# A change to a kernel

A Trainium2 kernel in raw Bass. Each change is traced through the code before it is run; then its result is given, and at the end why.

## The inputs

From the reference program:

~~~python
kernel_name = 'mk_conv_attn_hybrid_d2_conv_nchw256_r2_53d833'
~~~

The reference program's inputs, by name, type and shape:

~~~text
x: float32 [4, 128, 32, 32]
L0_conv_theta_w: float32 [64, 128]
L0_conv_phi_w: float32 [64, 128]
L0_conv_proj_w: float32 [128, 128]
L1_attn_Wk: float32 [128, 128]
L1_attn_bk: float32 [128]
L1_attn_Wq: float32 [128, 128]
L1_attn_bq: float32 [128]
L1_attn_Wv: float32 [128, 128]
L1_attn_bv: float32 [128]
L1_ffn_Wg: float32 [128, 8]
L1_ffn_bg: float32 [8]
L1_ffn_W1: float32 [8, 128, 512]
L1_ffn_b1: float32 [8, 512]
L1_ffn_W2: float32 [8, 512, 128]
L1_ffn_b2: float32 [8, 128]
~~~

## The kernel

This version passes the check below. Parts that the changes do not touch are left out, as marked.

~~~python
import math
from contextlib import ExitStack
import concourse.bass as bass
from concourse import mybir
F32 = mybir.dt.float32
# ... lines 6 to 11 stand in the diff
AX = mybir.AxisListType
P = 128
B = 4
S = 1024
T = S // P
TT = B * T
PAIRS = T // 2
# ... lines 19 to 22 left out
WS = 64.0
HALF = 512
VW = P + 1
CST = 128.0
RK = 0.5 ** (1.0 / 3.0)
TOP = 2.0 ** 15
E = 8
HID = 512
HC = HID // P
TR = 2 * P
CAP = TT * P + TR
CT = CAP // TR
MT = TT
FIRST = 8
SECOND = 8
THIRD = (2 * TT - E) // 2 - FIRST - SECOND
WHOLE = FIRST + SECOND + THIRD
HALVES = 2 * TT + E - 1 - 2 * WHOLE
REST = HALVES + HALVES % 2
# ... lines 42 to 48 stand in the diff
    ds = bass.ds
    with ExitStack() as ctx:
        def sb(name, shape, dt):
            return ctx.enter_context(nc.sbuf_tensor(name, shape, dt))
        def ps(name, shape, dt=F32):
            return ctx.enter_context(nc.psum_tensor(name, shape, dt))
        def sem(name):
            return ctx.enter_context(nc.semaphore(name))
        X = sb("X", [P, B, S], F32)
        X16 = sb("X16", [P, 2, S], F16)
# ... lines 59 to 65 stand in the diff
        VL = sb("VL", [P, 4, T, P], F16)
        EH = sb("EH", [P, 2, T, S], F16)
        EL = sb("EL", [P, 2, T, S], F16)
        E32 = sb("E32", [P, 2, S], F32)
        mx = sb("mx", [P, T], F32)
        mx16 = sb("mx16", [P, 2, PAIRS], F16)
        ident16 = sb("ident16", [P, P], F16)
        ident32 = sb("ident32", [P, P], F32)
        ones16 = sb("ones16", [P, P], F16)
        B2 = sb("B2", [P, P], F16)
        B232 = sb("B232", [P, P], F32)
        pick = sb("pick", [P, E, P], F16)
        W32 = sb("W32", [P, 5, P], F32)
        W16 = sb("W16", [P, 2, 3, 2, P], F16)
# ... lines 80 to 86 stand in the diff
        lnc = sb("lnc", [P, 2], F32)
        lnv = sb("lnv", [P, 2], F32)
# ... lines 89 to 97 left out
        WG16 = sb("WG16", [P, 2, E], F16)
# ... lines 99 to 101 left out
        topf = sb("topf", [P, 2, T], F32)
# ... lines 103 to 108 left out
        picked = sb("picked", [P, E, T], F16)
        tri = sb("tri", [P, P], F16)
# ... lines 111 to 116 left out
        posi = sb("posi", [P, 2, B * T], U32)
        gap = sb("gap", [P, B, T], F32)
# ... lines 119 to 127 stand in the diff
        half_ends = sb("half_ends", [P, MT], F32)
        iotaj = sb("iotaj", [P, max(REST, THIRD)], F32)
# ... lines 130 to 145 left out
        tabf = sb("tabf", [P, 2, WHOLE + REST], F32)
        tabi = sb("tabi", [P, 2, WHOLE + REST], I32)
        padrow = sb("padrow", [P, E], I32)
        ones16f = sb("ones16f", [P, 2 * E], F32)
        W1H = sb("W1H", [P, E * HID], F16)
        W1L = sb("W1L", [P, E * HID], F16)
        QK0 = QK[:].rearrange("p a b c -> p (a b c)")
        W2HL = QK0[:, 0:8 * S].rearrange("p (g k d) -> p g k d", g=E * HC, k=2)
# ... lines 154 to 161 stand in the diff
               for t in (EL0, QK0[:, 8 * S:]) for b in range(t.shape[1] // (2 * TR))]
        yid = sb("yid", [P, Y_BUFS, 2], U32)
        VL0 = VL[:].rearrange("p a t c -> p (a t c)")
# ... lines 165 to 172 stand in the diff
        PR = ps("PR", [P, 2, HALF])
        GR = PV[:, 1, 0:3 * P]
# ... lines 175 to 183 left out
        vecs = sem("vecs")
# ... lines 185 to 188 left out
        w1_in = sem("w1_in")
        w1_row_in = sem("w1_row_in")
        w1_zeroed = sem("w1_zeroed")
# ... lines 192 to 223 left out
        iotas = sem("iotas")
        tri_zero = sem("tri_zero")
        wexp_in = sem("wexp_in")
        wexp_scaled = sem("wexp_scaled")
# ... lines 228 to 234 left out
        scattered = [sem(f"scattered{c}") for c in range(B)]
# ... lines 236 to 242 left out
        pad_done = sem("pad_done")
        pad_static = sem("pad_static")
# ... lines 245 to 250 stand in the diff
        hl_ready = sem("hl_ready")
        y_full = sem("y_full")
# ... lines 253 to 308 left out
        def rows_half(h):
            return MX[:, h * HALF:(h + 1) * HALF].bitcast(F16)
# ... lines 311 to 331 left out
        def loads_of(j):
            return sum(16 if k < WHOLE else 16 * len(halves(k)) for k in range(j % IN_BUFS, j + 1, IN_BUFS))
        block = ctx.enter_context(nc.Block())
        @block.sync
        def _(sp):
# ... lines 337 to 341 left out
            for j, (w, bias) in enumerate(((Wq, bq), (Wk, bk), (Wv, bv))):
                sp.dma_start(W32[:, 2 + j, :], w).then_inc(b_in, 16)
                sp.dma_start(W0b[:, j, :], w[0, :].partition_broadcast(P)).then_inc(b_in, 16)
            sp.dma_start(Wg32[:], Wg).then_inc(g_in, 16)
            sp.dma_start(Wg0b[:], Wg[0, :].partition_broadcast(P)).then_inc(g_in, 16)
# ... lines 347 to 352 left out
                sp.dma_start(B232[r:r + E, :], b2).then_inc(b2_in, 16)
            def row(m, h):
# ... lines 355 to 369 stand in the diff
                    sp.dma_start(Xw.rearrange("p (e c d) -> p e c d", e=E, c=HC),
                                 W2.rearrange("e (c h) d -> h e c d", c=HC)).then_inc(wexp_in, 16)
                row(m, 0)
# ... lines 373 to 379 stand in the diff
                if m == 1:
# ... lines 381 to 399 stand in the diff
                    k = listed_at(j, q)
                    r = sp.value_load(tabi[0:1, 0, k:k + 1], min_val=0, max_val=2 * E * CT + E - 1)
                    sp.dma_start(tin[:, b, q], zbuf[ds(r * P, P), :]).then_inc(tin_full[b], 16)
            H = T // 2
            def load_outputs(k, first, n):
                y_rows = ybuf[2 * P * first:2 * P * (first + n), :].rearrange("(t p s) c -> p t s c", p=P, s=2)
# ... lines 406 to 411 left out
            def written(tiles_):
                for b in range(Y_BUFS):
# ... lines 414 to 420 stand in the diff
            for j in range(FIRST):
                load_tile(j)
            sp.wait_ge(table_ready, 4)
            sp.wait_ge(scattered[2], 16 * 2 * T)
# ... lines 425 to 432 stand in the diff
                load_tile(j)
# ... lines 434 to 446 left out
        def _(pool):
            nc.gpsimd.memset(ident32[:], 0.0).then_inc(zero_ready, 1)
            pool.wait_ge(zero_ready, 1)
            nc.gpsimd.affine_select(out=ident32[:], in_=ident32[:], compare_op=ALU.not_equal, fill=1.0, base=0,
                                    pattern=[[-1, P]], channel_multiplier=1).then_inc(zero_ready, 1)
# ... lines 452 to 461 stand in the diff
            iot(iotaj[:], [[1, max(REST, THIRD)]], base=0, **kw).then_inc(iotas, 1)
            iot(ecap[:], [[CAP, E]], base=0, **kw).then_inc(iotas, 1)
            iot(ecapt[:], [[CT, E]], base=0, **kw).then_inc(iotas, 1)
            iot(ecaph[:], [[2 * CT, E]], base=0, **kw).then_inc(iotas, 1)
            iot(start[:], [[CAP, E]], base=0, **kw).then_inc(iotas, 1)
            nc.gpsimd.memset(restart[:], 1.0).then_inc(iotas, 1)
# ... lines 468 to 474 stand in the diff
            nc.gpsimd.memset(QK[0:CE, :, 1, :], 0.0).then_inc(preset, 1)
# ... lines 476 to 478 left out
            nc.gpsimd.memset(ZZ[:, :, 0:1], CST).then_inc(preset, 1)
            nc.gpsimd.memset(ZZ[:, :, P:P + 1], 0.0).then_inc(preset, 1)
# ... lines 481 to 487 left out
            def scatter(first, n):
                for k in range(first, first + n):
# ... lines 490 to 496 stand in the diff
            for s in STEPS:
# ... lines 498 to 501 left out
                def normalise(a_, i):
                    n = i + (PAIRS * a_ + 1)
                    t = ds(i * 2 + T * (a_ % B), 2)
                    k = ds(i * 2, 2)
# ... lines 506 to 512 left out
                    nc.gpsimd.tensor_tensor(ZZ[:, t, 1:P], ZC[:, :, 1:P], wide(rstd[:, a_ % 2, k], 1), ALU.mult)
                    nc.gpsimd.tensor_tensor(Z[:, :, 1:P], ZC[:, :, 1:P], wide(rstd[:, a_ % 2, k], 1), ALU.mult).then_inc(zh_ready, 1)
                def split_last(i):
                    pool.wait_ge(z_ready, i + 1)
                    t = T * (a % B) + 2 * i
                    nc.gpsimd.tensor_tensor(ZZ[:, t:t + 2, P + 1:2 * P], (Z, ZC)[i % 2][:, :, 1:P], ZZ[:, t:t + 2, 1:P],
                                            ALU.subtract).then_inc(z_split, 1)
                def split(a_, i):
                    pool.wait_ge(zh_ready, i + (PAIRS * a_ + 1))
                    t = ds(i * 2 + T * (a_ % B), 2)
                    nc.gpsimd.tensor_tensor(ZZ[:, t, P + 1:2 * P], Z[:, :, 1:P], ZZ[:, t, 1:P], ALU.subtract) \
                        .then_inc(z_split, 1)
                def e_low(w, i):
                    pool.wait_ge(sc_free, second_half(i + PAIRS * w, 1) + 2)
                    c = slice(HALF, S)
                    nc.gpsimd.tensor_tensor(EL[:, w % 2, ds(i * 2, 2), c], E32h[1], EH[:, w % 2, ds(i * 2, 2), c],
                                            ALU.subtract).then_inc(e32_free[1], 1)
                def e_low_first(i):
                    pool.wait_ge(sc_free, (2 if isinstance(i, int) and i == 0 else first_half(i, 1)) + 2)
                    c = slice(0, HALF)
                    nc.gpsimd.tensor_tensor(EL[:, 0, ds(i * 2, 2), c], E32h[0], EH[:, 0, ds(i * 2, 2), c],
# ... lines 534 to 541 left out
                    if late is not None:
                        e_low(*late)
# ... lines 544 to 552 stand in the diff
                                                ALU.subtract).then_inc(w1_augmented, 1)
                    pair(0, before)
                    if s == 2:
                        pool.wait_ge(w1_in, 32)
# ... lines 557 to 587 left out
            def put(j):
                b = j % Y_BUFS
                pool.wait_ge(y_ready, j + 1)
                for q in halves(j):
                    nc.gpsimd.indirect_dma_start(
                        out=ybuf, out_offset=bass.IndirectOffsetOnAxis(ap=yid[:, b, q:q + 1], axis=0),
                        in_=y32[b][:, q, :], in_offset=None).then_inc(y_out[b], 16)
# ... lines 595 to 597 left out
        def _(pe):
# ... lines 599 to 604 left out
            for s in STEPS:
# ... lines 606 to 616 left out
                def transposes(i):
# ... lines 618 to 621 left out
                    for h in range(2):
                        for q in range(2):
                            t = i * 2 + (T * (v % B) + q)
                            at = h * 256 + q * P
                            last = mm(o_[:, at:at + P], ZZ[:, ds(t, 1), h * P:(h + 1) * P], ident16[:], True, True)
# ... lines 627 to 629 left out
                def values(i, v=v):
# ... lines 631 to 635 left out
                    for q in range(2):
                        c = i * 256 + q * P
                        o_ = o[:, q * P:(q + 1) * P]
                        mm(o_, xh[:, ds(c, P)], W16[:, lay, 2, 0, :], True, False)
                        mm(o_, xh[:, ds(c, P)], W16[:, lay, 2, 1, :], False, False)
                        last = mm(o_, xl[:, ds(c, P)], W16[:, lay, 2, 0, :], False, True)
                    last.then_inc(pr_full[bank], 1)
                def projected(name, i, v=v):
# ... lines 644 to 647 left out
                    mm(o_, W16[:, lay, j, 0, :], xh[:, ds(i * 256, 256)], True, False)
# ... lines 649 to 900 left out
            FT = [PR[:, h, :].bitcast(F16) for h in range(2)]
            def rows_T(j):
                pe.wait_ge(tin_full[j % IN_BUFS], loads_of(j))
                if j >= 2:
                    pe.wait_ge(zt_ready, j - 1)
# ... lines 906 to 918 left out
            def hidden(j):
# ... lines 920 to 922 left out
                pe.wait_ge(zt_ready, j + 1)
                if j >= 2:
                    pe.wait_ge(hl_ready, j - 1)
                for q in (None,) if j < WHOLE else halves(j):
                    e = expert(j, q)
                    r = slice(0, TR) if q is None else slice(q * P, (q + 1) * P)
                    for c in range(HC):
                        o_ = WIDE[b][:, c * TR:(c + 1) * TR][:, r]
                        w = ds(e * HID + c * P, P)
                        mm(o_, W1H[:, w], zT[:, b, 0, r], True, False)
                        mm(o_, W1H[:, w], zT[:, b, 1, r], False, False)
                        last = mm(o_, W1L[:, w], zT[:, b, 0, r], False, True)
                last.then_inc(h_full, 1)
            def output(j):
# ... lines 937 to 940 left out
                for q in halves(j):
                    if q == 0 or j >= WHOLE:
                        e = expert(j, q)
                        both = [W2HL[:, ds(e * HC + c, 1), :, :] for c in range(HC)]
                        mine = pick[:, ds(e, 1), :]
                    o_ = MX[:, b * HALF + q * TR:b * HALF + (q + 1) * TR]
                    for c in range(HC):
                        k = slice(c * TR + q * P, c * TR + (q + 1) * P)
# ... lines 949 to 972 left out
            for j in range(2, NT):
                if j == FIRST:
                    pe.wait_ge(table_ready, 4)
                if j == FIRST + SECOND:
# ... lines 977 to 1003 left out
        def _(act):
            def cp(o, i_, scale=1.0):
                return nc.scalar.activation(o, i_, ACT.Copy, scale=scale)
            nc.scalar.preload_act_table_set("natural_log_exp_and_others")
            act.wait_ge(wt_full, 1)
            for j in range(2):
                for h in range(2):
                    cp(W16[:, 0, j, 0, CE * h:CE * h + CE], SC[:, 0, CE * j:CE * j + CE], WS)
            cp(W16[:, 0, 2, 0, :], SC[:, 0, P:2 * P], WS).then_inc(w_hi, 1)
            def later_weights():
                act.wait_ge(aug_full, 1)
                cp(WT32[:].rearrange("p a b -> p (a b)"), GR[:, 0:2 * P]).then_inc(aug_copied, 1)
                cp(W16[:, 1, 2, 0, :], W32[:, 4, :], WS)
                cp(WG16[:, 0, :], Wg32[:], WS).then_inc(w_hi, 1)
                act.wait_ge(b2_in, 32)
                act.wait_ge(b2_zeroed, 1)
                for r in (0, 32):
                    cp(B2[r:r + E, :], B232[r:r + E, :], WS).then_inc(b2_high, 1)
            def gram_high():
                act.wait_ge(gram_full, 1)
                cp(W16[:, 1, 0, 0, :], GR[:, 2 * P:3 * P], WS).then_inc(w_hi, 1)
            FT = [PR[:, h, 0:TR].bitcast(F16) for h in range(2)]
# ... lines 1026 to 1032 stand in the diff
                def high_x():
                    if v > 0:
# ... lines 1035 to 1037 left out
                    cp(X16h[:], X[:, v, :]).then_inc(x_hi, 1)
                def residual_stream(v, n):
                    act.wait_ge(mx_full, n)
                    cp(TOK[:, T * v:T * v + T, :], MX[:]).then_inc(mx_free, 1)
# ... lines 1042 to 1048 stand in the diff
                    o = X16 if v >= UNITS else QK[:, slot(v), 2:4, :]
                    cp(o[:, :, ds(i * 256, 256)], rows_product().rearrange("p (h c) -> p h c", h=2)) \
                        .then_inc(pr_free[bank], 1)
                def values(i, v=v):
                    bank, product_ = product(v, "values")
                    act.wait_ge(pr_full[bank], used(v, "values", i) + 1)
                    cp(VH[:, v % 4, ds(i * 2, 2), 0:P], product_, 1 / WS).then_inc(pr_high[bank], 1)
                def projected(name, i, v=v):
                    bank, product_ = product(v, name)
                    act.wait_ge(pr_full[bank], used(v, name, i) + 1)
                    c = ds(i * 256, 256)
                    if name == "queries":
                        cp(QH[:, slot(v), c], product_, 1 / WS).then_inc(pr_high[bank], 1)
                    else:
                        cp(KH[0:CE, slot(v), c], product_[0:CE, :], 1 / WS)
                        cp(KL[CE:P, slot(v), c], product_[CE:P, :], 1 / WS).then_inc(pr_high[bank], 1)
                def exponentials(x, i, p, h):
# ... lines 1066 to 1075 left out
                    nc.scalar.activation(EH[:, x % 2, ds(i * 2 + p, 1), c], SC[:, p, :], ACT.Exp, scale=sc) \
                        .then_inc(sc_free, 1)
                def rstds(a_, i):
                    k = i + (PAIRS * a_ + 1)
                    act.wait_ge(mv_ready, 2 * i + (T * a_ + 2))
                    nc.scalar.activation(lnv[:], mv[:, a_ % 2, ds(i * 2, 2), 1], ACT.Ln, bias=lnc[:, 0:1]) \
# ... lines 1082 to 1122 left out
                def normalise(a_, i):
# ... lines 1124 to 1126 left out
                    for q in range(2):
                        k = 2 * i + q
                        t = T * (a_ % B) + k
                        for o_ in ((Z, ZC)[n % 2][:, q, 1:P], ZZ[:, t, 1:P]):
# ... lines 1131 to 1133 left out
                def turned():
                    for h in range(2):
                        act.wait_ge(mx_full, n_mx + h + 1)
                        c = slice(h * HALF, (h + 1) * HALF)
                        cp(X16[:, :, c], rows_half(h).rearrange("p (k c) -> p k c", k=2)).then_inc(mx_free, 1)
                def second_weights(i):
                    act.wait_ge(wexp_in, 16)
                    g = slice(i * T, (i + 1) * T)
                    cp(W2HL[:, g, 0, :], Xg[:, g, :], WS).then_inc(wexp_scaled, 1)
# ... lines 1143 to 1185 left out
                def residual_half(w, h):
                    act.wait_ge(tok_full, 2 * (w - 1) + h + 1)
                    t = T * w + h * PAIRS
                    cp(TOK[:, t:t + PAIRS, :], PV[:, 1, :]).then_inc(tok_free, 1)
# ... lines 1190 to 1234 left out
            def gelu(j):
# ... lines 1236 to 1239 left out
                nc.scalar.activation(h_, h_, ACT.Gelu, scale=1 / WS).then_inc(h_ready, 1)
# ... lines 1241 to 1243 left out
                cp(high, h_).then_inc(hh_ready, 1)
# ... lines 1245 to 1251 left out
            def second_results(k):
                act.wait_ge(y_in[k], 16)
                for t in range(PAIRS * k, PAIRS * (k + 1)):
                    y = yin[t // T][:, t % T, 1, :]
                    last = cp(y, y, WT[:, 1, t:t + 1])
                last.then_inc(y_scaled, 1)
            def result(k):
                act.wait_ge(o_full, k + 1)
                c = slice(k % 2 * HALF, (k % 2 + 1) * HALF)
                cp(X[:, k // 2, c], WIDE[k // 2 % 2][:, c]).then_inc(o_ready, 1)
# ... lines 1262 to 1266 left out
            for k in range(2 * (B - 1) - 2, 2 * B):
                result(k)
# ... lines 1269 to 1282 stand in the diff
            nc.vector.memset(bases[:, 2 * E:], float(2 * E * CT))
            nc.vector.memset(rec[:], 0.0).then_inc(mx_free, 1)
# ... lines 1285 to 1288 left out
            nc.vector.memset(nt[:], 0.0).then_inc(pr_free[0], 1)
            nc.vector.memset(r0[:], 0.0).then_inc(pr_free[1], 1)
# ... lines 1291 to 1296 stand in the diff
                    w = W16[:, 0, j, :, CE * h:CE * h + CE]
                    nc.vector.scalar_tensor_tensor(out=w[:, 1, :], in0=SC[:, 0, CE * j:CE * j + CE], scalar=WS,
                                                   in1=w[:, 0, :], op0=ALU.mult, op1=ALU.subtract)
            nc.vector.scalar_tensor_tensor(out=W16[:, 0, 2, 1, :], in0=SC[:, 0, P:2 * P], scalar=WS,
                                           in1=W16[:, 0, 2, 0, :], op0=ALU.mult, op1=ALU.subtract).then_inc(w_ready, 1)
            def augment():
                dve.wait_ge(vecs, 2)
                dve.wait_ge(b_in, 16 * 9)
                nc.vector.scalar_tensor_tensor(out=W32[:, 2:5, :], in0=W0b[:], scalar=nvec[:, 0:1],
                                               in1=W32[:, 2:5, :], op0=ALU.mult, op1=ALU.add)
                dve.wait_ge(g_in, 48)
                nc.vector.scalar_tensor_tensor(out=Wg32[:], in0=Wg0b[:], scalar=nvec[:, 0:1], in1=Wg32[:],
                                               op0=ALU.mult, op1=ALU.add).then_inc(vecs, 1)
                dve.wait_ge(vecs, 3)
                nc.vector.tensor_scalar(Wg32[:], Wg32[:], svec[:, 0:1], None, ALU.mult)
                nc.vector.tensor_scalar(W32[:, 2:5, :], W32[:, 2:5, :], svec[:, 0:1], None, ALU.mult) \
                    .then_inc(augmented, 1)
            def later_weights():
                dve.wait_ge(w_hi, 3)
                for o, i_ in ((W16[:, 1, 0, :, :], GR[:, 2 * P:3 * P]), (W16[:, 1, 2, :, :], W32[:, 4, :])):
                    nc.vector.scalar_tensor_tensor(out=o[:, 1, :], in0=i_, scalar=WS, in1=o[:, 0, :], op0=ALU.mult,
                                                   op1=ALU.subtract).then_inc(w_ready, 1)
                nc.vector.scalar_tensor_tensor(out=WG16[:, 1, :], in0=Wg32[:], scalar=WS, in1=WG16[:, 0, :],
                                               op0=ALU.mult, op1=ALU.subtract).then_inc(w_ready, 1)
                dve.wait_ge(b2_high, 2)
                r = slice(32, 32 + E)
# ... lines 1323 to 1329 stand in the diff
                links += 1
                instruction.then_inc(chain, 1)
                dve.wait_ge(chain, links)
            def tops(c):
# ... lines 1334 to 1338 left out
                    nc.vector.max_index(topi[:, t, :], top[:, t, :], lg[:, t, :])
                nc.vector.tensor_tensor(gap[:, c, :], top[:, :, 1], top[:, :, 0], ALU.subtract).then_inc(gap_ready, 1)
# ... lines 1341 to 1347 stand in the diff
                link(last)
                nc.vector.tensor_tensor(picked[:], hot[:, 0], hot[:, 1], ALU.add).then_inc(picked_ready, 1)
            def weigh(part, t):
                dve.wait_ge(egap_ready, part)
                link(nc.vector.tensor_scalar(den[:, t], egap[:, t], 1.0, WS, ALU.add, ALU.mult))
                link(nc.vector.reciprocal(WT[:, 0, t], den[:, t]))
                link(nc.vector.tensor_tensor(WT[:, 1, t], egap[:, t], WT[:, 0, t], ALU.mult))
            def place(c):
# ... lines 1356 to 1359 left out
                link(nc.vector.tensor_tensor_scan(flat(befo), sums_[:, E * T - 1:2 * E * T - 1], flat(restart), 0.0,
                                                  ALU.add, ALU.mult))
                link(nc.vector.tensor_tensor(rank_base[:], befo[:], start[:].unsqueeze(2).to_broadcast([P, E, T]),
                                             ALU.add))
                nc.vector.tensor_tensor(flat(rows), sums_[:, 0:E * T], flat(rank_base), ALU.add)
                last = nc.vector.tensor_tensor(start[:], rank_base[:, :, T - 1],
                                               sums_[:, E * T:].rearrange("p (e t) -> p e t", e=E)[:, :, T - 1], ALU.add)
# ... lines 1367 to 1386 left out
            def segment_ends(segs):
                link(nc.vector.tensor_tensor_scan(ends[:, 0:segs], ones16f[:, 0:segs], tiles[:, 0:segs], 0.0, ALU.mult,
                                                  ALU.add))
# ... lines 1390 to 1398 left out
            def summed_past(at, n, segs):
                link(nc.vector.reduce_sum(tabf[:, 1, at:at + n], by_tile(past_at, n, segs), AX.X))
            def summed_jumps(at, n, segs):
                link(nc.vector.reduce_sum(tabf[:, 0, at:at + n], by_tile(jump_at, n, segs), AX.X))
            def listed(at, n, segs):
                j0 = slice(at, at + n)
                nc.vector.scalar_tensor_tensor(out=tabi[:, 0, j0], in0=tabf[:, 0, j0], scalar=bases[:, 0:1],
                                               in1=iotaj[:, 0:n], op0=ALU.add, op1=ALU.add).then_inc(table_ready, 1)
                if segs > E:
                    link(nc.vector.scalar_tensor_tensor(out=tabf[:, 1, j0], in0=by_tile(past_at, n, segs)[:, :, E - 1],
                                                        scalar=float(-E), in1=tabf[:, 1, j0], op0=ALU.mult,
                                                        op1=ALU.add))
                nc.vector.tensor_scalar(tabi[:, 1, j0], tabf[:, 1, j0], float(E - 1), None, ALU.min) \
                    .then_inc(table_ready, 1)
            def not_done(until_=takes[:, 0:E], k=0):
                link(nc.vector.tensor_tensor(bases[:, k:k + E], ecapt[:], done[:], ALU.add))
                link(nc.vector.tensor_tensor(tiles[:, k:k + E], until_, done[:], ALU.subtract))
            def taken(n, segs=E):
# ... lines 1417 to 1419 left out
                for k in range(0, segs, E):
                    link(nc.vector.tensor_tensor(done[:], done[:], takes[:, k:k + E], ALU.add))
            def third_tiles():
                link(nc.vector.tensor_tensor(until[:], touched_tiles[:], whole_tiles[:], ALU.min))
                not_done(until[:])
                link(nc.vector.tensor_tensor(bases[:, E:2 * E], ecapt[:], until[:], ALU.add))
                link(nc.vector.tensor_tensor(tiles[:, E:2 * E], whole_tiles[:], until[:], ALU.subtract))
            def last_halves():
                link(nc.vector.tensor_scalar(done[:], done[:], 2.0, None, ALU.mult))
                link(nc.vector.tensor_tensor(until[:], done[:], touched[:], ALU.max))
                link(nc.vector.tensor_tensor(bases[:, 0:E], ecaph[:], done[:], ALU.add))
                link(nc.vector.tensor_tensor(tiles[:, 0:E], until[:], done[:], ALU.subtract))
                link(nc.vector.tensor_tensor(bases[:, E:2 * E], ecaph[:], until[:], ALU.add))
                link(nc.vector.tensor_tensor(tiles[:, E:2 * E], total[:], until[:], ALU.subtract))
            for s in STEPS:
# ... lines 1435 to 1446 left out
                def values(i):
                    bank, product_ = product(v, "values")
                    dve.wait_ge(pr_high[bank], highs(v, "values", i) + 1)
                    low(VL[:, v % 4, ds(i * 2, 2), :], product_.rearrange("p (t c) -> p t c", c=P),
                        VH[:, v % 4, ds(i * 2, 2), 0:P]).then_inc(pr_free[bank], 1)
                def queries(i):
                    bank, product_ = product(v, "queries")
                    dve.wait_ge(pr_high[bank], highs(v, "queries", i) + 1)
                    c = ds(i * 256, 256)
                    r_ = slice(CE if v < B else 0, P)
                    low(QL[r_, slot(v), c], product_[r_, :], QH[r_, slot(v), c]).then_inc(pr_free[bank], 1)
                def keys(i):
                    bank, product_ = product(v, "keys")
                    dve.wait_ge(pr_high[bank], highs(v, "keys", i) + 1)
                    c = ds(i * 256, 256)
# ... lines 1462 to 1467 left out
                def scaled(h):
# ... lines 1469 to 1471 left out
                    nc.vector.tensor_scalar(mx16[:, h, :], mx[:, PAIRS * h:PAIRS * (h + 1)],
                                            -1.0 / (TOP if m < B else CST), None, ALU.mult).then_inc(mx_scaled, 1)
# ... lines 1474 to 1477 left out
                def e_low(i):
# ... lines 1479 to 1481 left out
                    nc.vector.tensor_tensor(EL[:, u % 2, ds(i * 2, 2), c], E32h[0], EH[:, u % 2, ds(i * 2, 2), c],
# ... lines 1483 to 1492 left out
                def residual(i, p):
                    k = i * 2 + (T * a + p)
                    t = ds(i * 2 + (T * (a % B) + p), 1)
                    dve.wait_ge(rec_ready, k + 1)
                    nc.vector.scalar_tensor_tensor(out=TOK[:, t, :], in0=PV[:, p, 0:P], scalar=rec[:, 0:1],
                                                   in1=TOK[:, t, :], op0=ALU.mult, op1=ALU.add).then_inc(pv_free, 1)
                def statistics(i, p):
                    nc.vector.bn_stats(stats[:, p, :], TOK[:, ds(i * 2 + (T * (a % B) + p), 1), :]) \
# ... lines 1501 to 1506 left out
                def newton_slope(a_, i):
                    dve.wait_ge(newton, i * 3 + (3 * PAIRS * a_ + 1))
                    nc.vector.scalar_tensor_tensor(out=nt2[:], in0=mv[:, a_ % 2, 2 * i:2 * i + 2, 1], scalar=EPS,
                                                   in1=nt[:], op0=ALU.add, op1=ALU.mult).then_inc(newton, 1)
# ... lines 1511 to 1521 left out
                def split(a_, i):
# ... lines 1523 to 1525 left out
                    nc.vector.tensor_tensor(ZZ[:, t:t + 2, P + 1:2 * P], (Z, ZC)[n % 2][:, :, 1:P], ZZ[:, t:t + 2, 1:P],
                                            ALU.subtract).then_inc(z_split, 1)
                def logits_whole():
# ... lines 1529 to 1534 left out
                    nc.vector.tensor_scalar(LG[:, v % 2], product_.rearrange("p (t e) -> p t e", e=E), 1 / WS, None,
                                            ALU.mult).then_inc(read, 1)
                    dve.wait_ge(read, n + (1 if s > UNITS else 2))
                def second_weights(i):
                    dve.wait_ge(wexp_scaled, PAIRS + (i + 2) % PAIRS + 1)
                    g = slice(i * T, (i + 1) * T)
                    nc.vector.scalar_tensor_tensor(out=W2HL[:, g, 1, :], in0=Xg[:, g, :], scalar=WS,
                                                   in1=W2HL[:, g, 0, :], op0=ALU.mult, op1=ALU.subtract) \
                        .then_inc(wexp_lo, 1)
                def first_weights(i):
# ... lines 1545 to 1551 stand in the diff
                routed = v is not None and v >= UNITS and not whole(v)
                def pair(i, before):
# ... lines 1554 to 1603 left out
                    if u == UNITS - 1 and i == PAIRS - 1:
                        counted_tiles(takes[:, 0:E], ALU.is_ge, TR, TR)
                def first_sums():
                    summed_past(0, FIRST, E)
                    summed_jumps(0, FIRST, E)
# ... lines 1609 to 1631 left out
                    if i > 0:
                        split(a, i - 1)
# ... lines 1634 to 1639 stand in the diff
                    statistics(0, 0)
                    sums(0, 1)
# ... lines 1642 to 1653 left out
                    segments_past(FIRST, E)
                    segment_jumps(FIRST, E)
# ... lines 1656 to 1660 left out
                    listed(0, FIRST, E)
                    last_unit_pair(2)
                    taken(FIRST)
# ... lines 1664 to 1707 left out
                nc.vector.tensor_tensor(low_, h_, high, ALU.subtract).then_inc(hl_ready, 1)
            def output(j):
# ... lines 1710 to 1721 stand in the diff
            def first_result(t):
                return nc.vector.scalar_tensor_tensor(out=TOK[:, t, :], in0=yin[t // T][:, t % T, 0, :],
                                                      scalar=WT[:, 0, t:t + 1], in1=TOK[:, t, :], op0=ALU.mult,
                                                      op1=ALU.add)
            def mix_half(k):
# ... lines 1727 to 1733 left out
                nc.vector.tensor_tensor(TOK[:, t, :], TOK[:, t, :], yin[k // 2][:, at, 1, :], ALU.add) \
                    .then_inc(summed, PAIRS)
                dve.wait_ge(summed, PAIRS * (k + 1))
            def mix_quarter(k):
# ... lines 1738 to 1741 left out
                for t in (t0, t0 + 1):
                    dve.wait_ge(mixed, t - (B - 1) * T + 1)
                    nc.vector.scalar_tensor_tensor(out=TOK[:, t, :], in0=yin[B - 1][:, t % T, 1, :],
                                                   scalar=WT[:, 1, t:t + 1], in1=TOK[:, t, :], op0=ALU.mult,
                                                   op1=ALU.add).then_inc(summed, 1)
            second_weights(1)
            counted_tiles(takes[:, 0:E], ALU.is_ge, TR, TR)
            counted_tiles(touched[:], ALU.is_gt, 0, P)
            counted_tiles(touched_tiles[:], ALU.is_gt, 0, TR)
# ... lines 1751 to 1753 left out
            for j in range(NT):
# ... lines 1755 to 1765 left out
                if j == 2:
                    summed_past(FIRST, SECOND, E)
                    summed_jumps(FIRST, SECOND, E)
                    listed(FIRST, SECOND, E)
                if j == 3:
                    taken(SECOND)
                if j == 4:
                    counted_tiles(whole_tiles[:], ALU.is_gt, P, TR)
# ... lines 1774 to 1780 left out
                if j == 7:
                    summed_past(FIRST + SECOND, THIRD, 2 * E)
                    summed_jumps(FIRST + SECOND, THIRD, 2 * E)
                    listed(FIRST + SECOND, THIRD, 2 * E)
# ... lines 1785 to 1809 left out
_SHAPES = {"x": (B, P, S), "L1_attn_bk": (1, P), "L1_attn_bq": (1, P), "L1_attn_bv": (1, P),
           "L1_ffn_bg": (1, E), "L1_ffn_b1": (1, E * HID), "L1_ffn_b2": (E, P)}
# ... lines 1812 to 1826 left out
~~~

## The check

Each version is built for the chip and then run in the instruction-level simulator with its race detector on. The run must end, and the outputs must be finite and agree with the reference within bounds. A version can fail by a data race, a semaphore race, a deadlock, NaN or inf, wrong values, a read of memory that it has not written, or a refusal by the build. The simulator fills memory that was never written with NaN and refuses most reads of bytes that still belong to an earlier tile.

## Change 1, to the kernel above

~~~diff
--- before.py
+++ after.py
@@ -6,6 +6,7 @@
 F16 = mybir.dt.float16
 BF16 = mybir.dt.bfloat16
 I32 = mybir.dt.int32
+I16 = mybir.dt.int16
 U32 = mybir.dt.uint32
 ALU = mybir.AluOpType
 ACT = mybir.ActivationFunctionType
@@ -42,7 +43,7 @@
 NT = WHOLE + REST // 2
 EARLY = WHOLE + E // 2
 ROW = 2 * P + 4
-PADS = E + E
+SENT = 2 * P
 IN_BUFS = 8
 Y_BUFS = 24
 def build(nc, x, theta_w, phi_w, proj_w, Wk, bk, Wq, bq, Wv, bv, Wg, bg, W1, b1, W2, b2, out):
@@ -59,7 +60,7 @@
         X16h, X16l = (X16[:, j] for j in range(2))
         TOK = sb("TOK", [P, TT, P], F32)
         ZZ = sb("ZZ", [P, TT, ROW], F16)
-        ZN = ZZ[:, :, 2 * P:ROW].bitcast(I32)
+        first_of, row_of = (ZZ[:, :, k].bitcast(I16) for k in (P, 2 * P))
         QK = sb("QK", [P, 3, 4, S], F16)
         QH, QL, KH, KL = (QK[:, :, j, :] for j in range(4))
         VH = sb("VH", [P, 4, T, VW], F16)
@@ -80,7 +81,7 @@
         W0b = sb("W0b", [P, 3, P], F32)
         WT32 = sb("WT32", [P, 2, P], F32)
         nvec = sb("nvec", [P, 1], F32)
-        svec = sb("svec", [P, 2], F32)
+        svec = sb("svec", [P, 1], F32)
         rec = sb("rec", [P, 1], F32)
         stats = sb("stats", [P, 2, 6], F32)
         mv = sb("mv", [P, 2, T, 2], F32)
@@ -119,9 +120,12 @@
         egap = sb("egap", [P, B * T], F32)
         den = sb("den", [P, B * T], F32)
         spare = sb("spare", [P, 1], F32)
+        spare2 = sb("spare2", [P, 1], F32)
+        svec1 = sb("svec1", [P, 1], F32)
         WT = sb("WT", [P, 2, TT], F32)
-        padid = sb("padid", [P, PADS, 2], I32)
-        zer = sb("zer", [P, 2 * P], F16)
+        token_row = sb("token_row", [P, TT], I32)
+        pad_row = sb("pad_row", [P, 1], I32)
+        pad = sb("pad", [P, SENT], F16)
         EH0, EH1 = (EH[:, j].rearrange("p a b -> p (a b)") for j in range(2))
         EL0, EL1 = (EL[:, j].rearrange("p a b -> p (a b)") for j in range(2))
         E32h = [E32[:, h].rearrange("p (t n) -> p t n", t=2) for h in range(2)]
@@ -154,8 +158,8 @@
         W10b = [t[:].bitcast(F32) for t in (W1H, W1L)]
         Xw = X[:].rearrange("p a b -> p (a b)")
         Xg = Xw.rearrange("p (g d) -> p g d", g=E * HC)
-        tin = EH0[:, 0:IN_BUFS * 2 * ROW].rearrange("p (b q r) -> p b q r", q=2, r=ROW)
-        zT = EH0[:, IN_BUFS * 2 * ROW:IN_BUFS * 2 * ROW + 4 * TR].rearrange("p (b h r) -> p b h r", b=2, h=2)
+        tin = EH0[:, 0:IN_BUFS * 2 * SENT].rearrange("p (b q r) -> p b q r", q=2, r=SENT)
+        zT = EH0[:, IN_BUFS * 2 * SENT:IN_BUFS * 2 * SENT + 4 * TR].rearrange("p (b h r) -> p b h r", b=2, h=2)
         hh, hl = (EH1[:, at:at + 2 * HC * TR].rearrange("p (b r) -> p b r", b=2)
                   for at in (4 * TR, 4 * TR + 2 * HC * TR))
         y32 = [t.bitcast(F32)[:, TR * b:TR * (b + 1)].rearrange("p (q c) -> p q c", q=2)
@@ -165,8 +169,8 @@
         half = EL1.shape[1] // 2
         yin = [t.bitcast(F32).rearrange("p (t s c) -> p t s c", t=T, s=2)
                for t in (EL1[:, 0:half], EL1[:, half:], VL0, EH0[:, half:])]
-        zbuf = nc.dram_tensor("zbuf", [E * CAP + E * P, ROW], F16, kind="Internal").ap()
-        ybuf = nc.dram_tensor("ybuf", [2 * TT * P + PADS * P, P], F32, kind="Internal").ap()
+        zbuf = nc.dram_tensor("zbuf", [E * CAP + E * P, SENT], F16, kind="Internal").ap()
+        ybuf = nc.dram_tensor("ybuf", [2 * TT * P + P, P], F32, kind="Internal").ap()
         SC = ps("SC", [P, 2, HALF])
         MX = ps("MX", [P, S])
         PV = ps("PV", [P, 2, HALF])
@@ -245,6 +249,7 @@
         tin_full = [sem(f"tin_full{b}") for b in range(IN_BUFS)]
         zt_full = sem("zt_full")
         zt_ready = sem("zt_ready")
+        zt_preset = sem("zt_preset")
         h_full = sem("h_full")
         h_ready = sem("h_ready")
         hh_ready = sem("hh_ready")
@@ -355,15 +360,15 @@
                 sp.wait_ge(mx_scaled, 2 * m + h + 1)
                 sp.dma_start(QL[0:1, slot(m), h * HALF:(h + 1) * HALF], mx16[:, h, :]).then_inc(row_in[h], 16)
             def expert_first_rows():
+                sp.wait_ge(w1_zeroed, 2)
                 for e in range(E):
-                    sp.dma_start(W10b[e // PAIRS][:, e % PAIRS * HID:(e % PAIRS + 1) * HID],
-                                 W1[e, 0, :].partition_broadcast(P)).then_inc(w1_row_in, 16)
+                    sp.dma_start(W10b[e // PAIRS][0:P - 1, e % PAIRS * HID:(e % PAIRS + 1) * HID],
+                                 W1[e, 0, :].partition_broadcast(P - 1)).then_inc(w1_row_in, 16)
             def unused_tiles():
-                sp.wait_ge(iotas, 7)
+                sp.wait_ge(iotas, 9)
                 unused = zbuf[E * CAP:, :].rearrange("(n p) r -> n p r", p=P)
                 for n in range(E):
-                    sp.dma_start(unused[n, :, 0:2 * P], zer[:]).then_inc(pad_static, 16)
-                    sp.dma_start(unused[n, :, 2 * P:ROW], padid[:, E + n].bitcast(F16)).then_inc(pad_static, 16)
+                    sp.dma_start(unused[n], pad[:]).then_inc(pad_static, 16)
             for m in range(UNITS):
                 if m == UNITS - 1:
                     sp.wait_ge(wexp_lo, PAIRS)
@@ -373,7 +378,8 @@
                 if m == 2:
                     sp.wait_ge(x_lo, B)
                     sp.wait_ge(mx_full, mx_base(1) + 1)
-                    sp.dma_start(Xw.rearrange("p (e h) -> p e h", e=E), W1.rearrange("e d h -> d e h")).then_inc(w1_in, 16)
+                    sp.dma_start(Xw[0:P - 1].rearrange("p (e h) -> p e h", e=E),
+                                 W1.rearrange("e d h -> d e h")[1:P]).then_inc(w1_in, 16)
                 row(m, 1)
                 if m == 0:
                     expert_first_rows()
@@ -381,19 +387,17 @@
                     unused_tiles()
                 if m == 2:
                     sp.wait_ge(w1_in, 16)
-                    sp.dma_start(Xw[0:1], b1).then_inc(w1_in, 16)
-            def pad(e):
+                    sp.dma_start(Xw[P - 1:P], b1).then_inc(w1_in, 16)
+            def pad_after(e):
                 r = sp.value_load(padrow[0:1, e:e + 1], min_val=e * CAP, max_val=e * CAP + TT * P)
-                rows_ = zbuf[ds(r, P), :]
-                sp.dma_start(rows_[:, 0:2 * P], zer[:]).then_inc(pad_done, 16)
-                sp.dma_start(rows_[:, 2 * P:ROW], padid[:, e].bitcast(F16)).then_inc(pad_done, 16)
+                sp.dma_start(zbuf[ds(r, P), :], pad[:]).then_inc(pad_done, 16)
             def load_tile(j):
                 b = j % IN_BUFS
                 if j >= IN_BUFS:
                     sp.wait_ge(y_ready, j - IN_BUFS + 1)
                 if j < WHOLE:
                     r = sp.value_load(tabi[0:1, 0, j:j + 1], min_val=0, max_val=E * CT - 1)
-                    sp.dma_start(tin[:, b], zbuf[ds(r * TR, TR), :].rearrange("(q p) r -> p q r", q=2)) \
+                    sp.dma_start(tin[:, b], zbuf[ds(r * TR, TR), :].rearrange("(p q) r -> p q r", q=2)) \
                         .then_inc(tin_full[b], 16)
                     return
                 for q in halves(j):
@@ -414,7 +418,7 @@
                     n = sum(len(halves(j)) for j in range(b, tiles_, Y_BUFS))
                     if n:
                         sp.wait_ge(y_out[b], 16 * n)
-            sp.wait_ge(pad_static, 16 * 2 * E)
+            sp.wait_ge(pad_static, 16 * E)
             sp.wait_ge(table_ready, 2)
             for c in range(2):
                 sp.wait_ge(scattered[c], 16 * 2 * T)
@@ -425,8 +429,8 @@
             sp.wait_ge(pad_ready, 1)
             for j in range(FIRST, FIRST + SECOND):
                 load_tile(j)
-                pad(j - FIRST)
-            sp.wait_ge(pad_done, 16 * 2 * E)
+                pad_after(j - FIRST)
+            sp.wait_ge(pad_done, 16 * E)
             sp.wait_ge(table_ready, 6)
             sp.wait_ge(scattered[3], 16 * 2 * T)
             for j in range(FIRST + SECOND, WHOLE):
@@ -452,10 +456,17 @@
             pool.wait_ge(zero_ready, 2)
             nc.gpsimd.tensor_copy(ident16[:], ident32[:]).then_inc(const_ready, 1)
             iot = nc.gpsimd.iota
-            iot(ZN[:, :, 0], [[2 * P, TT]], base=0, channel_multiplier=2).then_inc(iotas, 1)
-            nc.gpsimd.memset(padid[:, :, 1], 2 * E).then_inc(iotas, 1)
-            iot(padid[:, :, 0], [[P, PADS]], base=2 * TT * P - 1, channel_multiplier=1).then_inc(iotas, 1)
-            nc.gpsimd.memset(zer[:], 0.0).then_inc(iotas, 1)
+            iot(token_row[:], [[2 * P, TT]], base=0, channel_multiplier=2).then_inc(iotas, 1)
+            iot(pad_row[:], [[1, 1]], base=2 * TT * P - 1, channel_multiplier=1).then_inc(iotas, 1)
+            nc.gpsimd.memset(pad[:], 0.0).then_inc(iotas, 1)
+            nc.gpsimd.memset(svec1[:], WS).then_inc(iotas, 1)
+            pool.wait_ge(iotas, 4)
+            nc.gpsimd.affine_select(out=svec1[:], in_=svec1[:], compare_op=ALU.not_equal, fill=WS / CST, base=1 - P,
+                                    pattern=[[0, 1]], channel_multiplier=1).then_inc(iotas, 1)
+            nc.gpsimd.memset(pad[:, P - 1:P].bitcast(I16), 2 * E).then_inc(iotas, 1)
+            nc.gpsimd.tensor_copy(pad[:, SENT - 1:SENT].bitcast(I16), pad_row[:]).then_inc(iotas, 1)
+            nc.gpsimd.tensor_copy(row_of, token_row[:]).then_inc(iotas, 1)
+            nc.gpsimd.memset(spare2[:], 0.0).then_inc(iotas, 1)
             kw = dict(channel_multiplier=0, allow_small_or_imprecise_dtypes=True)
             iot(iota_e[:], [[1, E], [0, T]], base=0, **kw).then_inc(iotas, 1)
             iot(half_ends[:], [[P, MT]], base=0, **kw).then_inc(iotas, 1)
@@ -468,7 +479,7 @@
             nc.gpsimd.memset(ones16f[:], 1.0).then_inc(iotas, 1)
             nc.gpsimd.memset(tri[:], 1.0).then_inc(tri_zero, 1)
             pool.wait_ge(tri_zero, 1)
-            pool.wait_ge(iotas, 13)
+            pool.wait_ge(iotas, 18)
             nc.gpsimd.affine_select(out=tri[:], in_=tri[:], compare_op=ALU.is_gt, fill=0.0, base=0,
                                     pattern=[[1, P]], channel_multiplier=-1).then_inc(iotas, 1)
             nc.gpsimd.memset(restart[:, :, 0:1], 0.0).then_inc(iotas, 1)
@@ -490,7 +501,7 @@
                     t, q = divmod(k, 2)
                     nc.gpsimd.indirect_dma_start(
                         out=zbuf, out_offset=bass.IndirectOffsetOnAxis(ap=posi[:, q, t:t + 1], axis=0),
-                        in_=ZZ[:, t, :], in_offset=None).then_inc(scattered[t // T], 16)
+                        in_=ZZ[:, t, 1:1 + SENT], in_offset=None).then_inc(scattered[t // T], 16)
             IN_UNIT = 4
             pool.wait_ge(x_hi, 2)
             nc.gpsimd.tensor_tensor(X16l[:], X[:, 1, :], X16h[:], ALU.subtract).then_inc(x_lo, 1)
@@ -544,9 +555,6 @@
                 if s < UNITS - 1:
                     if s == 1:
                         pool.wait_ge(w1_row_in, 16 * E)
-                        for t in W10b:
-                            nc.gpsimd.memset(t[0:1, :], 0.0).then_inc(w1_zeroed, 1)
-                        pool.wait_ge(w1_zeroed, 2)
                     def expert_rows(i):
                         c = slice(i * S, (i + 1) * S)
                         nc.gpsimd.tensor_tensor(Xw[:, c], Xw[:, c], W10b[i // 2][:, i % 2 * S:(i % 2 + 1) * S],
@@ -1026,7 +1034,10 @@
             def rows_T(j):
                 act.wait_ge(zt_full, j + 1)
                 r = slice(0, len(halves(j)) * P)
-                cp(zT[:, j % 2, :, r], FT[j % 2].rearrange("p (h r) -> p h r", h=2)[:, :, r]).then_inc(zt_ready, 1)
+                if j == 0:
+                    act.wait_ge(zt_preset, 2)
+                cp(zT[0:P - 1, j % 2, :, r], FT[j % 2].rearrange("p (h r) -> p h r", h=2)[0:P - 1, :, r]) \
+                    .then_inc(zt_ready, 1)
             for s in STEPS:
                 u, a, m, v = roles(s)
                 n_mx = mx_pairs(s)
@@ -1042,7 +1053,7 @@
                 def first_weights(i):
                     act.wait_ge(w1_augmented, HIGH_AFTER[i])
                     c = slice(i * S, (i + 1) * S)
-                    cp(W1H[:, c], Xw[:, c], svec[:, 1:2]).then_inc(wexp_scaled, 1)
+                    cp(W1H[:, c], Xw[:, c], svec1[:]).then_inc(wexp_scaled, 1)
                 def transposed(i):
                     bank, product_ = product(v, "rows")
                     act.wait_ge(pr_full[bank], used(v, "rows", i) + 1)
@@ -1269,14 +1280,12 @@
         @block.vector
         def _(dve):
             nc.vector.memset(nvec[:], -1.0)
-            nc.vector.memset(svec[:, 0:1], 1.0)
-            nc.vector.memset(svec[:, 1:2], WS).then_inc(vecs, 1)
+            nc.vector.memset(svec[:], 1.0).then_inc(vecs, 1)
             nc.vector.memset(ones16[:], 1.0).then_inc(const_ready, 1)
             nc.vector.memset(B2[:], 0.0).then_inc(b2_zeroed, 1)
             dve.wait_ge(vecs, 1)
             nc.vector.memset(nvec[0:1, :], 0.0)
-            nc.vector.memset(svec[0:1, 0:1], 1.0 / CST)
-            nc.vector.memset(svec[0:1, 1:2], WS / CST).then_inc(vecs, 1)
+            nc.vector.memset(svec[0:1], 1.0 / CST).then_inc(vecs, 1)
             nc.vector.memset(VH[:, :, :, P:VW], 1.0)
             nc.vector.memset(done[:], 0.0)
             nc.vector.memset(bases[:, 0:2 * E], float(E * CT))
@@ -1291,6 +1300,8 @@
             nc.vector.memset(mv[:], 0.0).then_inc(pr_free[2], 1)
             nc.vector.memset(nt2[:], 0.0).then_inc(pv_free, 2)
             nc.vector.memset(rstd[:], 0.0).then_inc(z_split, 1)
+            for t in W10b:
+                nc.vector.memset(t[96:P, :], 0.0).then_inc(w1_zeroed, 1)
             dve.wait_ge(w_hi, 1)
             for j in range(2):
                 for h in range(2):
@@ -1323,7 +1334,7 @@
                 nc.vector.scalar_tensor_tensor(out=B2[r, :], in0=B232[r, :], scalar=WS, in1=B2[r, :], op0=ALU.mult,
                                                op1=ALU.subtract).then_inc(b2_ready, 1)
             dve.wait_ge(const_ready, 2)
-            dve.wait_ge(iotas, 15)
+            dve.wait_ge(iotas, 20)
             links = 0
             def link(instruction):
                 nonlocal links
@@ -1341,7 +1352,7 @@
                 link(nc.vector.memset(spare[:], 0.0))
                 link(nc.vector.tensor_copy(topf[:], topi[:, :, 0:2].rearrange("p t s -> p s t")))
             def picks(c):
-                nc.vector.tensor_copy(ZN[:, T * c:T * c + T, 1], topf[:, 0, :])
+                nc.vector.tensor_copy(first_of[:, T * c:T * c + T], topf[:, 0, :])
                 for q in range(2):
                     last = nc.vector.tensor_tensor(hot[:, q], iota_e[:],
                                                    topf[:, q:q + 1, :].to_broadcast([P, E, T]), ALU.is_equal)
@@ -1545,7 +1556,7 @@
                     dve.wait_ge(wexp_scaled, i + 1)
                     dve.wait_ge(w1_augmented, LOW_AFTER[i])
                     c = slice(i * S, (i + 1) * S)
-                    nc.vector.scalar_tensor_tensor(out=W1L[:, c], in0=Xw[:, c], scalar=svec[:, 1:2], in1=W1H[:, c],
+                    nc.vector.scalar_tensor_tensor(out=W1L[:, c], in0=Xw[:, c], scalar=svec1[:], in1=W1H[:, c],
                                                    op0=ALU.mult, op1=ALU.subtract).then_inc(wexp_lo, 1)
                 on_a, on_m, on_u, on_v = (r is not None for r in (a, m, u, v))
                 first_before = pair_before(s)
@@ -1634,6 +1645,8 @@
                 if s == UNITS:
                     for part in (newton_square, newton_slope, newton_end, shift):
                         part(*first_before)
+                    for h in range(2):
+                        nc.vector.memset(zT[96:P, :, h, :], (CST, 0.0)[h]).then_inc(zt_preset, 1)
                     sums(0, 0)
                     residual(0, 0)
                     written(0, 0)
@@ -1710,12 +1723,12 @@
                 b = j % Y_BUFS
                 if j >= Y_BUFS:
                     dve.wait_ge(y_out[b], 32 * (j // Y_BUFS))
-                words = tin[:, j % IN_BUFS, :, 2 * P:ROW].bitcast(I32)
+                first_, row_ = (tin[:, j % IN_BUFS, :, k].bitcast(I16) for k in (P - 1, SENT - 1))
                 n = len(halves(j))
                 for r in (slice(0, 2),) if j < WHOLE else [slice(q, q + 1) for q in halves(j)]:
                     k = listed_at(j, r.start)
-                    nc.vector.scalar_tensor_tensor(out=yid[:, b, r], in0=words[:, r, 1], scalar=tabf[:, 1, k:k + 1],
-                                                   in1=words[:, r, 0], op0=ALU.not_equal, op1=ALU.add)
+                    nc.vector.scalar_tensor_tensor(out=yid[:, b, r], in0=first_[:, r], scalar=tabf[:, 1, k:k + 1],
+                                                   in1=row_[:, r], op0=ALU.not_equal, op1=ALU.add)
                 dve.wait_ge(y_full, j + 1)
                 sums = MX[:, (j % 2) * HALF:(j % 2 + 1) * HALF].rearrange("p (q k d) -> p q d k", q=2, k=2)
                 nc.vector.reduce_sum(y32[b][:, 0:n, :], sums[:, 0:n], AX.X).then_inc(y_ready, 1)
~~~

### Trace

1. The hunks, in order.
 - `I16` is added. `PADS` goes and `SENT = 256` comes; `ROW` stays 260.
 - `ZN` becomes `first_of` (ZZ column 128) and `row_of` (column 256).
 - `svec` shrinks; `svec1`, `spare2`, `token_row`, `pad_row` and `pad` are new.
 - `tin`, `zT`, `zbuf` use 256-element rows; `ybuf` has 8192+128 rows.
 - SP: W1 rows 1..127 go to partitions 0..126 and b1 to 127. Pad writes are one DMA each. Whole tiles load as `(p q)`.
 - Pool: new iota section, counts 18 and 20. The scatter source is columns 1..256. The W10b zeroing leaves Pool.
 - ACT: zT copies cover 127 partitions after `zt_preset`. `svec1` scales W1H.
 - DVE: zeroes `t[96:P]` of W10b, presets `zT[96:P]`, writes `first_of`, builds `yid` from I16 words.

2. Row layout. ZZ holds CST in column 0, high parts in 1..127, column 128, low parts in 129..255, then column 256. `ZZ[:, t, 1:1 + SENT]` gives row positions 0..126 high, 127 `first_of`, 128..254 low, 255 `row_of`. The readers take `k in (P - 1, SENT - 1)`, that is 127 and 255. The positions agree.

3. Does `first_of` corrupt the earlier transposes? They read `ZZ[..., h * P:(h + 1) * P]`, so h = 1 includes column 128, preset to 0.0. `picks(c)` needs `topf`, which needs the logits, which need those transposes for sample c. The write follows the last such use of that column, and the split writes start at `P + 1`. The dependency settles it.

4. Iota counts. `token_row`, `pad_row`, `pad`, `svec1` give 1..4, then `pool.wait_ge(iotas, 4)`. The affine_select, pad memset, two copies and `spare2` give 5..9. SP waits for 9, so both words of `pad` are written. iota_e 10, half_ends 11, iotaj 12, ecap 13, ecapt 14, ecaph 15, start 16, restart 17, ones16f 18: the Pool wait is 18. The tri and restart operations make 20, the DVE wait. All increments come from Pool. Old counts were 13 and 15 with four leading increments; the shift of five matches.

5. `svec1`: affine value is p - 127, nonzero for p < 127, so WS stays there; partition 127 gets WS/CST. ACT reads it after `w1_augmented`, raised by Pool after its own wait for iotas 18. DVE reads after iotas 20. Both reads are ordered.

6. W1 path. Each W10b tensor has 2048 fp32 columns, four experts of 512. DVE zeroes partitions 96..127, raising `w1_zeroed` to 2 before `dve.wait_ge(w_hi, 1)`. SP waits for 2, then writes partitions 0..126; row 127 stays zero. Pool waits `w1_row_in` 16·E, and those DMAs followed the zeroing, so the removed Pool wait is covered. Can SP hang? DVE reaches the memsets after start-up work only. Xw partition 127 gets b1 after `w1_in` 16, and Pool waits 32. Weight partition k now holds feature k+1, matching zT row k. Constant row: CST · b1 · WS/CST = WS·b1, correct.

7. zT preset. `zT` is EH0 elements 4096..5119, inside 8192. DVE fills partitions 96..127 with 128.0 and 0.0, `zt_preset` reaches 2, and ACT waits for 2 at j = 0 before writing 0..126. Row 127 is never overwritten by ACT. Start partition 96 is a quadrant boundary.

8. Is EH0 still live at `s == UNITS`? Roles are left out. EH is indexed by unit parity, and the last unit is 7, parity 1. DVE first runs `newton_square` and the rest of `first_before`, for the previous unit's last pair. Those need its statistics, hence its residual, hence the PE products that read EH[:, 0] and EL[:, 0]. SP also begins filling `tin`, in EH0, during this step on `table_ready` 2. The space is free by then.

9. Pointer words through the transposes. Row ids reach 8191+127 = 8318, below 0x7C00 as fp16 bits, and the first expert is at most 16. Both patterns are finite, so even a multiplying transpose makes no NaN. Their results land in partition 127, which `[0:P - 1]` leaves out. Lines 906 to 918 are unseen; slices of `tin` by P still fit a 256-wide row.

10. `(p q)` order: tile row 2p+q goes to `tin[p, q]`. Its id is in the same row, and `yid[:, b, q]` pairs with `y32[b][:, q, :]`, so any permutation in a tile is harmless. A whole tile belongs to one expert, since r ≤ E·CT - 1. Trips j = 0, 15 and 27 use b = 0, 7 and 3.

11. Operand legality. `yid` takes two I16 SBUF inputs on the same partitions, an fp32 pointer scalar and U32 output; values under 8320 are exact in fp32. I16 and F16 have the same size, so the strided bitcasts hold. The DMA source at column 1 is 2-byte aligned. Pool touches no PSUM.

12. Pad ids. Formerly each pad block had its own 128 rows of `ybuf`; now every block yields 8191+p+1 = 8192..8319. Bounds: 8320 rows, so it fits. Within one indirect DMA the pads come from a single block, so the ids are distinct. That also holds for a whole tile's q = 0 and q = 1.

13. Across DMAs: `put(j)` for two tail tiles, or for two unused halves, writes the same rows, and `put` waits only for `y_ready`, not for the earlier scatter. The Trainium skill (DMA page) says that DMAs on one queue are not ordered at completion. WHOLE = 28 and HALVES = 15, so several such writes per run are likely. Does the value matter? The shown output view covers token rows only (lines 406 to 411 are unseen), and two token ids per token, row and row+1, stay below 8192. The garbage rows would be finite and unread. This is a genuine unordered overlap; it matters only if the detector resolves scatter rows in DRAM and treats these same-queue scatters as unordered.

14. Pad DMA counts: `pad_static` gets 8 increments of 16 and the wait is 16·E. `pad_done` likewise. `pad_after` sits after the `pad_ready` wait. Both close.

15. Weighing. Layout, counts, bias row and zT life hold together. No deadlock, NaN or wrong value follows from a printed line. The one open fault is the overlapping write of discarded pad rows from step 13, a possible data race. The riskiest new SBUF access is the zT preset, closed by `first_before` and `act.wait_ge(zt_preset, 2)`. The forecast is a pass, with the shared pad rows as the main doubt.

Verdict before the run: it passes the check (chance of passing: 64 in 100).

### Result

The version failed with a data race.

~~~text
RaceCondition: Single-core race (core 0)
WRITE(ybuf) without proper synchronization with prior op WRITE(ybuf) that updates y_out17 to 16, but this WRITE only waited on y_out17 >= 0. Both are SDMA packets (numbered per (queue, engine) ring, over the whole run, in the order their producers registered them): prior is packet #98 on SWDGE queue 0 (qPoolDynamic) engine 14; current is packet #120 on SWDGE queue 0 (qPoolDynamic) engine 12: different SDMA engines of one queue, and nothing but a waited semaphore orders packets across engines. Remedy: wait the earlier DMA's semaphore before issuing the later one, or keep every packet of one des [cut]
Prior Instruction I-1920 :  PL DMACopy out=[dt.float32@ybuf_set:[[128, 8320], [1, 128]]] in=[dt.float32@QK_set+4352:[[6144, 128], [1, 128]], dt.uint32@yid_set+34:[[48, 128], [1, 1]], R[Pool_last_index_1918]] queue=qPoolDynamic mode=Copy oob_is_err=True cce_op=AluOpType.bypass single_packet=False ant_dge_precooked=False  update:S[y_out17]+=16
Current Instruction I-1997 :  PL DMACopy out=[dt.float32@ybuf_set:[[128, 8320], [1, 128]]] in=[dt.float32@EL_set+1024:[[8192, 128], [1, 128]], dt.uint32@yid_set+8:[[48, 128], [1, 1]], R[Pool_last_index_1995]] queue=qPoolDynamic mode=Copy oob_is_err=True cce_op=AluOpType.bypass single_packet=False ant_dge_precooked=False  update:S[y_out4]+=16
~~~

## Trying a fix

Steps 12 and 13 found it: every pad block yields rows 8192..8319 of `ybuf`, and packets #98 (engine 14, `y_out17`) and #120 (engine 12, `y_out4`) are scatters by `put` from buffers 17 and 4, which wait on neither's semaphore. Each of the 2·E blocks needs its own 128 rows; waits would serialise the scatters instead. The message's remedy is cut.

~~~diff
--- before.py
+++ after.py
@@ -45,4 +45,5 @@
 ROW = 2 * P + 4
 SENT = 2 * P
+PADS = E + E
 IN_BUFS = 8
 Y_BUFS = 24
@@ -125,6 +126,7 @@
         WT = sb("WT", [P, 2, TT], F32)
         token_row = sb("token_row", [P, TT], I32)
-        pad_row = sb("pad_row", [P, 1], I32)
-        pad = sb("pad", [P, SENT], F16)
+        pad_row = sb("pad_row", [P, PADS], I32)
+        pad = sb("pad", [P, SENT + 2 * PADS], F16)
+        pad_ends = pad[:, SENT:].rearrange("p (n k) -> p n k", k=2)
         EH0, EH1 = (EH[:, j].rearrange("p a b -> p (a b)") for j in range(2))
         EL0, EL1 = (EL[:, j].rearrange("p a b -> p (a b)") for j in range(2))
@@ -171,5 +173,5 @@
                for t in (EL1[:, 0:half], EL1[:, half:], VL0, EH0[:, half:])]
         zbuf = nc.dram_tensor("zbuf", [E * CAP + E * P, SENT], F16, kind="Internal").ap()
-        ybuf = nc.dram_tensor("ybuf", [2 * TT * P + P, P], F32, kind="Internal").ap()
+        ybuf = nc.dram_tensor("ybuf", [2 * TT * P + PADS * P, P], F32, kind="Internal").ap()
         SC = ps("SC", [P, 2, HALF])
         MX = ps("MX", [P, S])
@@ -369,5 +371,6 @@
                 unused = zbuf[E * CAP:, :].rearrange("(n p) r -> n p r", p=P)
                 for n in range(E):
-                    sp.dma_start(unused[n], pad[:]).then_inc(pad_static, 16)
+                    sp.dma_start(unused[n, :, 0:SENT - 2], pad[:, 0:SENT - 2]).then_inc(pad_static, 16)
+                    sp.dma_start(unused[n, :, SENT - 2:SENT], pad_ends[:, E + n]).then_inc(pad_static, 16)
             for m in range(UNITS):
                 if m == UNITS - 1:
@@ -391,5 +394,7 @@
             def pad_after(e):
                 r = sp.value_load(padrow[0:1, e:e + 1], min_val=e * CAP, max_val=e * CAP + TT * P)
-                sp.dma_start(zbuf[ds(r, P), :], pad[:]).then_inc(pad_done, 16)
+                rows_ = zbuf[ds(r, P), :]
+                sp.dma_start(rows_[:, 0:SENT - 2], pad[:, 0:SENT - 2]).then_inc(pad_done, 16)
+                sp.dma_start(rows_[:, SENT - 2:SENT], pad_ends[:, e]).then_inc(pad_done, 16)
             def load_tile(j):
                 b = j % IN_BUFS
@@ -419,5 +424,5 @@
                     if n:
                         sp.wait_ge(y_out[b], 16 * n)
-            sp.wait_ge(pad_static, 16 * E)
+            sp.wait_ge(pad_static, 16 * 2 * E)
             sp.wait_ge(table_ready, 2)
             for c in range(2):
@@ -431,5 +436,5 @@
                 load_tile(j)
                 pad_after(j - FIRST)
-            sp.wait_ge(pad_done, 16 * E)
+            sp.wait_ge(pad_done, 16 * 2 * E)
             sp.wait_ge(table_ready, 6)
             sp.wait_ge(scattered[3], 16 * 2 * T)
@@ -458,5 +463,5 @@
             iot = nc.gpsimd.iota
             iot(token_row[:], [[2 * P, TT]], base=0, channel_multiplier=2).then_inc(iotas, 1)
-            iot(pad_row[:], [[1, 1]], base=2 * TT * P - 1, channel_multiplier=1).then_inc(iotas, 1)
+            iot(pad_row[:], [[P, PADS]], base=2 * TT * P - 1, channel_multiplier=1).then_inc(iotas, 1)
             nc.gpsimd.memset(pad[:], 0.0).then_inc(iotas, 1)
             nc.gpsimd.memset(svec1[:], WS).then_inc(iotas, 1)
@@ -465,5 +470,5 @@
                                     pattern=[[0, 1]], channel_multiplier=1).then_inc(iotas, 1)
             nc.gpsimd.memset(pad[:, P - 1:P].bitcast(I16), 2 * E).then_inc(iotas, 1)
-            nc.gpsimd.tensor_copy(pad[:, SENT - 1:SENT].bitcast(I16), pad_row[:]).then_inc(iotas, 1)
+            nc.gpsimd.tensor_copy(pad_ends[:, :, 1].bitcast(I16), pad_row[:]).then_inc(iotas, 1)
             nc.gpsimd.tensor_copy(row_of, token_row[:]).then_inc(iotas, 1)
             nc.gpsimd.memset(spare2[:], 0.0).then_inc(iotas, 1)
~~~

The sixteen blocks now give ids 8192 to 10239, disjoint and inside `ybuf`'s 10240 rows, and their fp16 bit patterns stay finite. The `iotas` counts do not move; `pad_static` and `pad_done` each receive sixteen increments of 16 and are waited for in full. The two DMAs of a block write disjoint columns. SBUF grows by about 124 bytes per partition. What remains is a second fault that the late race hid. Chance of passing: 86 in 100.

The patched version passed the check.

The run confirms that separate ids per pad block remove the race; the patched version was not run on a chip. It cures the fault without new waits and gives up the single DMA per pad block. Buffer 4's second use does follow `dve.wait_ge(y_out[b], 32 * (j // Y_BUFS))`, but that wait is for the scatters of the buffer's first use and does not cover `put(17)`, issued after them; `y_out17` is not waited for before the second write. That these two tiles hold pads rests on left-out routing.

## Why change 1 failed

Packets on different engines of one queue are not ordered by the queue; the message says so, and the DMA page of the Trainium skill agrees. Before the change, `padid` with step `P` over `PADS` blocks and the `PADS * P` extra rows of `ybuf` gave each block private destinations, so no order was needed.

On a chip (not run) the order is equally undefined, but these rows are discarded. The four `yin` buffers cover 4·8·256 = 8192 rows, exactly the token rows; the calls to `load_outputs` are left out. Only the checker objects.

The trace in hindsight. Steps 12 and 13 reached the cause. Step 13 then treated the overlap as a fault only if the detector resolves scatter rows in DRAM and takes same-queue scatters as unordered, and step 15 forecast a pass.

That was assumed leniently. The check names a data race as a failure, and step 13 had itself cited the rule that one queue does not order completion. Whether the rows are read afterwards matters for values and does not order two writes.

Step 8's account of when `tin` starts to fill rests on left-out roles and was not proved, though the patched version passed with that part unchanged.

To carry over. When a change merges per-block dummy destinations of indirect DMAs into one shared set of rows, check for a waited semaphore between any two scatters that can carry those ids; discarded data still fails a race check.
